# A change to a kernel

A Trainium2 kernel in Tile. Each change is traced through the code before it is run; then its result is given, and at the end why.

## The inputs

From the reference program:

~~~python
kernel_name = 'mk_perceiver_d2_seqx_r4_3895b4'
~~~

The reference program's inputs, by name, type and shape:

~~~text
x: float32 [64, 32, 256]
ctx_1024: float32 [64, 257, 256]
mask_SxS2_ik1: int32 [32, 257]
L0_xattn_Wq: float32 [256, 256]
L0_xattn_bq: float32 [256]
L0_xattn_Wk: float32 [256, 256]
L0_xattn_bk: float32 [256]
L0_xattn_Wv: float32 [256, 256]
L0_xattn_bv: float32 [256]
L0_attn_ln1_g: float32 [256]
L0_attn_ln1_b: float32 [256]
L0_attn_ln2_g: float32 [256]
L0_attn_ln2_b: float32 [256]
L0_attn_time_decay: float32 [256]
L0_attn_time_first: float32 [256]
L0_attn_tm_k: float32 [1, 1, 256]
L0_attn_tm_v: float32 [1, 1, 256]
L0_attn_tm_r: float32 [1, 1, 256]
L0_attn_Wk: float32 [256, 256]
L0_attn_Wv: float32 [256, 256]
L0_attn_Wr: float32 [256, 256]
L0_attn_Wo: float32 [256, 256]
L0_attn_cm_k: float32 [1, 1, 256]
L0_attn_cm_r: float32 [1, 1, 256]
L0_attn_Wck: float32 [1024, 256]
L0_attn_Wcr: float32 [256, 256]
L0_attn_Wcv: float32 [256, 1024]
L0_ffn_Wg: float32 [256, 8]
L0_ffn_We: float32 [8, 256, 256]
L0_ffn_be: float32 [8, 256]
L1_xattn_wq: float32 [256, 256]
L1_xattn_wk: float32 [128, 256]
L1_xattn_wv: float32 [128, 256]
L1_xattn_wo: float32 [256, 256]
L1_xattn_ln_gamma: float32 [256]
L1_xattn_ln_beta: float32 [256]
L1_attn_in_proj_w: float32 [1024, 256]
L1_attn_in_proj_b: float32 [1024]
L1_attn_conv_w: float32 [512, 1, 4]
L1_attn_conv_b: float32 [512]
L1_attn_x_proj_w: float32 [33, 512]
L1_attn_x_proj_b: float32 [33]
L1_attn_A_log: float32 [512, 16]
L1_attn_D: float32 [512]
L1_attn_out_proj_w: float32 [256, 512]
L1_attn_out_proj_b: float32 [256]
L1_attn_ln_gamma: float32 [256]
L1_attn_ln_beta: float32 [256]
L1_ffn_gate_w: float32 [8, 256]
L1_ffn_gate_b: float32 [8]
L1_ffn_rms_w: float32 [8]
L1_ffn_w1: float32 [8, 256, 512]
L1_ffn_b1: float32 [8, 512]
L1_ffn_w2: float32 [8, 512, 256]
L1_ffn_b2: float32 [8, 256]
~~~

## The kernel

This version passes the check below. Parts that the changes do not touch are left out, as marked.

~~~python
from contextlib import ExitStack
import concourse.bass as bass
import concourse.tile as tile
from concourse import mybir
from concourse.masks import make_identity
from concourse._compat import with_exitstack
F32 = mybir.dt.float32
BF16 = mybir.dt.bfloat16
I32 = mybir.dt.int32
AF = mybir.ActivationFunctionType
ALU = mybir.AluOpType
AX = mybir.AxisListType
P = 128
NB, T, S, D = 64, 32, 257, 256
NTOK = NB * T
NT = NTOK // P
NBLK = 4
BT = NTOK // NBLK
NEG = -1.0e9
BIG = -1.0e38
MAGIC = 12582912.0
LN_EPS = 1e-5
RMS_EPS = 1e-6
F32_EPS = 1.1920928955078125e-07
_CHAN = [
# ... lines 26 to 32 left out
    ("L1_ffn_b1", 32),
]
CHAN_AT, _n = {}, 0
for _name, _k in _CHAN:
    CHAN_AT[_name] = _n
    _n += _k
NCHAN = _n
class Ctx:
    def after(self, later, earlier):
        self.tc.add_manual_dep(
            later.ins, earlier.ins.name,
            mybir.DependencyInfo(mybir.DependencyClass.NoSync, mybir.DependencyReason.DATA), reason="order",
        )
def _consts(k):
    nc, c = k.nc, k.const
    k.ident = c.tile([P, P], F32, name="ident", tag="ident")
    make_identity(nc, k.ident)
    k.identb = c.tile([P, P], BF16, name="identb", tag="identb")
    nc.vector.tensor_copy(k.identb, k.ident)
    k.ones = c.tile([P, P], F32, name="ones", tag="ones")
    nc.gpsimd.memset(k.ones, 1.0)
    k.bmask = c.tile([P, 4], F32, name="bmask", tag="bmask")
    nc.vector.tensor_reduce(k.bmask, k.ident.rearrange("p (j n) -> p j n", n=32), AX.X, ALU.add)
    k.chan = c.tile([P, NCHAN], F32, name="chan", tag="chan")
    nc.scalar.dma_start(k.chan, k.i["chan"])
def _chan(k, name, j=0):
    at = CHAN_AT[name] + j
    return k.chan[:, at : at + 1]
def _rsqrt(k, out, in_, scale, eps):
    nc, n, f = k.nc, in_.shape[0], in_.shape[1]
    v = k.small.tile([P, 16], F32, name="rs_v", tag="rs_v")[:n, :f]
    r = k.small.tile([P, 16], F32, name="rs_r", tag="rs_r")[:n, :f]
    t = k.small.tile([P, 16], F32, name="rs_t", tag="rs_t")[:n, :f]
    nc.gpsimd.tensor_scalar(v, in_, scale, eps, ALU.mult, ALU.add)
    nc.scalar.activation(r, v, AF.Ln)
    nc.scalar.activation(r, r, AF.Exp, scale=-0.5)
    nc.gpsimd.tensor_tensor(t, r, r, ALU.mult)
    nc.gpsimd.tensor_tensor(t, t, v, ALU.mult)
    nc.gpsimd.tensor_scalar(t, t, -0.5, 1.5, ALU.mult, ALU.add)
    nc.gpsimd.tensor_tensor(out, r, t, ALU.mult)
def _stats(k, tiles, tag):
    nc = k.nc
    mv = k.small.tile([P, 4, 2], F32, name="mv", tag=f"mv{tag}")
    for j, t in enumerate(tiles):
        st = k.small.tile([P, 6], F32, name="st", tag="st")
        nc.vector.bn_stats(st, t)
        nc.vector.bn_aggr(mv[:, j, :], st)
    rstd = k.small.tile([P, 4], F32, name="rstd", tag=f"rstd{tag}")
    _rsqrt(k, rstd, mv[:, :, 1], 1.0, LN_EPS)
    return mv, rstd
def _norm(k, out, x, mv, rstd, j):
    k.nc.vector.tensor_scalar(out, x, mv[:, j, 0:1], rstd[:, j : j + 1], ALU.subtract, ALU.mult)
def _to_channels(k, tiles, evac, new=None):
    for c in range(2):
        ps = new([P, BT], "tps") if new else k.psa.tile([P, BT], F32, name="tps", tag="a")
        for j, t in enumerate(tiles):
            k.nc.tensor.transpose(ps[:, j * P : (j + 1) * P], t[:, c * P : (c + 1) * P], k.ident)
        evac(c, ps)
def _load_w(k, pool, name, nk, n, eng=None):
    t = pool.tile([P, nk, n], F32, name=f"w_{name}", tag=f"w_{name}")
    (eng or k.nc.sync).dma_start(t, k.i[name].rearrange("(k p) n -> p k n", p=P))
    return t
def stage0(k):
    nc, i = k.nc, k.i
    with ExitStack() as es:
        w = es.enter_context(k.tc.tile_pool(name="w0", bufs=1))
        blk = es.enter_context(k.tc.tile_pool(name="blk0", bufs=2))
        ld = es.enter_context(k.tc.tile_pool(name="ld0", bufs=2))
        wk = es.enter_context(k.tc.tile_pool(name="wk0", bufs=2))
        wq = _load_w(k, w, "L0_xattn_WqT", 2, D)
        wkk = _load_w(k, w, "L0_xattn_Wk", 2, D)
        wv = _load_w(k, w, "L0_xattn_WvT", 2, D)
        bv = w.tile([1, D], F32, name="bv", tag="bv")
        nc.scalar.dma_start(bv, i["L0_xattn_bv"])
        mask = w.tile([P, S], I32, name="mask", tag="mask")
        for j in range(4):
            nc.scalar.dma_start(mask[32 * j : 32 * j + 32, :], i["mask_SxS2_ik1"])
        off = w.tile([P, S], I32, name="off", tag="off")
        nc.vector.tensor_scalar(off, mask, 0.0, None, ALU.is_equal)
        neg = w.tile([P, S], F32, name="neg", tag="neg")
        nc.gpsimd.memset(neg, NEG)
        for b in range(NBLK):
            xs = k.x[4 * b : 4 * b + 4]
            mv, rstd = _stats(k, xs, "0")
            xn = []
            for j in range(4):
                t = wk.tile([P, D], F32, name="xn", tag="xn", bufs=4)
                _norm(k, t, xs[j], mv, rstd, j)
                xn.append(t)
            xnT = blk.tile([P, 2, BT], F32, name="xnT", tag="xnT", bufs=1)
            _to_channels(k, xn, lambda c, ps: nc.scalar.copy(xnT[:, c, :], ps))
            qT = blk.tile([P, 2, BT], F32, name="qT", tag="qT", bufs=1)
            for o in range(2):
                ps = k.psa.tile([P, BT], F32, name="qps", tag="a")
# ... lines 127 to 129 left out
            qk = blk.tile([P, 2, BT], F32, name="qk", tag="qk")
            for d in range(2):
                ps = k.psa.tile([P, BT], F32, name="qkps", tag="a")
# ... lines 133 to 135 left out
            qb = k.small.tile([P, 4], F32, name="qb", tag="qb")
            ps = k.psb.tile([P, 4], F32, name="qbps", tag="b")
# ... lines 138 to 144 left out
            for j in range(4):
                g = 4 * b + j
                cT = ld.tile([P, 2, 4, S], F32, name="cT", tag="cT")
                nc.sync.dma_start(cT, i["ctxT"][g])
                cn = ld.tile([P, 4, 2, D], F32, name="cn", tag="cn")
                for e in range(4):
                    nc.sync.dma_start(cn[:, e], i["ctx"][4 * g + e, 0 : 2 * P, :].rearrange("(m p) d -> p m d", p=P))
                cl = ld.tile([4, D], F32, name="cl", tag="cl")
                nc.sync.dma_start(cl, i["ctx"][4 * g : 4 * g + 4, 2 * P, :])
                _quant_ctx(k, g, cT, cn, cl, wk)
                sc = k.psa.tile([P, S], F32, name="sc", tag="a")
# ... lines 156 to 162 left out
                s = wk.tile([P, S], F32, name="s", tag="s")
                nc.vector.tensor_scalar(s, sc, qb[:, j : j + 1], None, ALU.add)
                nc.vector.copy_predicated(s, off, neg)
                nm = k.small.tile([P, 1], F32, name="nm", tag="nm")
                nc.vector.tensor_reduce(nm, s, AX.X, ALU.max, negate=True)
                sm = k.small.tile([P, 1], F32, name="sm", tag="sm")
                p = wk.tile([P, S], F32, name="p", tag="p")
                nc.scalar.activation(p, s, AF.Exp, bias=nm, accum_out=sm)
                rs = k.small.tile([P, 1], F32, name="rs", tag="rs")
                nc.vector.reciprocal(rs, sm)
                pl = k.small.tile([P, 4], F32, name="pl", tag="pl")
                nc.vector.tensor_scalar(pl, k.bmask, p[:, 2 * P : 2 * P + 1], None, ALU.mult)
                pt_ps = k.psb.tile([P, 3, P], F32, name="pt_ps", tag="b")
# ... lines 176 to 178 left out
                pt = wk.tile([P, 3, P], F32, name="pt", tag="pt")
                nc.scalar.copy(pt[:, 0:2, :], pt_ps[:, 0:2, :])
                nc.scalar.copy(pt[0:4, 2, :], pt_ps[0:4, 2, :])
                av_ps = k.psb.tile([P, D], F32, name="av_ps", tag="b")
# ... lines 183 to 187 left out
                av = wk.tile([P, D], F32, name="av", tag="av")
                nc.scalar.activation(av, av_ps, AF.Copy, scale=rs)
                avT_ps = k.psb.tile([P, 2, P], F32, name="avT_ps", tag="b")
                for c in range(2):
                    nc.tensor.transpose(avT_ps[:, c, :], av[:, c * P : (c + 1) * P], k.ident)
                avT = wk.tile([P, 2, P], F32, name="avT", tag="avT")
                nc.scalar.copy(avT, avT_ps)
                o_ps = k.psb.tile([P, D], F32, name="o_ps", tag="b")
# ... lines 196 to 199 left out
def _quant_ctx(k, g, cT, cn, cl, pool):
    nc = k.nc
    ss = k.small.tile([P, 9], F32, name="ss", tag="q_ss9")
    am = k.small.tile([P, 9], F32, name="am", tag="q_am9")
    nc.gpsimd.memset(ss[:, 8:9], float(D))
    nc.gpsimd.memset(am[:, 8:9], 1.0)
    for t in range(8):
        junk = pool.tile([P, D], F32, name="junk", tag="junk", bufs=1)
        nc.scalar.activation(junk, cn[:, t % 4, t // 4, :], AF.Square, accum_out=ss[:, t : t + 1])
    junk = pool.tile([P, D], F32, name="junk", tag="junk", bufs=1)
    nc.scalar.activation(junk[0:4], cl, AF.Square, accum_out=ss[0:4, 8:9])
    nc.vector.tensor_reduce(am[:, 0:8].rearrange("p (m e) -> p e m", m=2), cn, AX.X, ALU.max, apply_absolute_value=True)
    nc.vector.tensor_reduce(am[0:4, 8:9], cl, AX.X, ALU.max, apply_absolute_value=True)
    rr = k.small.tile([P, 9], F32, name="rr", tag="q_rr9")
    _rsqrt(k, rr, ss, 1.0 / D, RMS_EPS)
    sq = k.small.tile([P, 2, 9], F32, name="sq", tag="q_sq9")
    _steps(k, am, rr, sq[:, 0, :], sq[:, 1, :])
    nc.gpsimd.tensor_copy(k.cdq[:, 8 * g : 8 * g + 8], sq[:, 1, 0:8])
    nc.gpsimd.tensor_copy(k.dql[:, g : g + 1], sq[0:4, 1, 8:9])
    sqT_ps = k.psb.tile([18, P], F32, name="sqT_ps", tag="b")
    nc.tensor.transpose(sqT_ps, sq.rearrange("p a t -> p (a t)"), k.ident)
    sqT = pool.tile([18, P], F32, name="sqT", tag="sqT", bufs=2)
# ... lines 222 to 226 left out
    scb = pool.tile([P, 4, S], F32, name="scb", tag="scb", bufs=2)
    nc.sync.dma_start(scb, k.steps[g, 0].partition_broadcast(P))
    r = pool.tile([P, 2, 4, S], F32, name="r", tag="q_r", bufs=1)
    nc.gpsimd.tensor_tensor(r, cT, scb.unsqueeze(1).to_broadcast([P, 2, 4, S]), ALU.mult)
    cq = pool.tile([P, 2, 4, S], BF16, name="cq", tag="cq", bufs=2)
    nc.vector.tensor_scalar(cq, r, MAGIC, MAGIC, ALU.add, ALU.subtract)
    nc.sync.dma_start(k.cq[g], cq)
def _steps(k, am, rr, sc, dq):
    nc = k.nc
    nc.vector.tensor_tensor(am, am, rr, ALU.mult)
    nc.vector.tensor_scalar(am, am, 1e-5, None, ALU.max)
    nc.vector.tensor_scalar(dq, am, 1.0 / 127.0, None, ALU.mult)
    nc.vector.reciprocal(sc, am)
    nc.vector.tensor_scalar(sc, sc, 127.0, None, ALU.mult)
    nc.vector.tensor_tensor(sc, sc, rr, ALU.mult)
def _quant_rows(k, src, rr, ints, dq):
    nc = k.nc
    am = k.small.tile([P, 4], F32, name="am", tag="q_am")
    nc.vector.tensor_reduce(am, src, AX.X, ALU.max, apply_absolute_value=True)
    sc = k.small.tile([P, 4], F32, name="qsc", tag="q_sc")
    _steps(k, am, rr, sc, dq)
    for t in range(4):
        nc.vector.tensor_scalar(src[:, t, :], src[:, t, :], sc[:, t : t + 1], MAGIC, ALU.mult, ALU.add)
    nc.vector.tensor_scalar(ints, src, MAGIC, 127.0, ALU.subtract, ALU.min)
def _shift_mix(k, pool, hT, names):
    nc = k.nc
    d = pool.tile([P, 2, 16, T], F32, name="d", tag="mix", bufs=4)
# ... lines 254 to 260 left out
    for n in names:
        o = pool.tile([P, 2, 16, T], F32, name="mix", tag="mix", bufs=4)
        for c in range(2):
            nc.vector.scalar_tensor_tensor(o[:, c], d[:, c], _chan(k, n, c), hT[:, c, :, 0:T], ALU.mult, ALU.add)
        outs.append(o.rearrange("p c b t -> p c (b t)"))
    return outs
def stage1(k):
    nc, i = k.nc, k.i
    with ExitStack() as es:
        w = es.enter_context(k.tc.tile_pool(name="w1", bufs=1))
        u = es.enter_context(k.tc.tile_pool(name="u1", bufs=12))
        wk = es.enter_context(k.tc.tile_pool(name="wk1", bufs=1))
# ... lines 273 to 275 left out
        wdec = w.tile([P, 2], F32, name="wdec", tag="wdec")
        at = CHAN_AT["L0_attn_time_decay"]
        nc.scalar.activation(wdec, k.chan[:, at : at + 2], AF.Exp)
        nc.vector.tensor_scalar(wdec, wdec, -1.0, None, ALU.mult)
        at = CHAN_AT["L0_attn_time_first"]
        uw = w.tile([P, 2], F32, name="uw", tag="uw")
        nc.vector.tensor_tensor(uw, wdec, k.chan[:, at : at + 2], ALU.add)
        def padded(name, fill, shape=(16, T + 1)):
            t = w.tile([P, *shape], F32, name=name, tag=name)
            nc.gpsimd.memset(t, fill)
            return t
        wt, kp, e1b, e2b, e2bv = [], [], [], [], []
        for c in range(2):
# ... lines 289 to 295 left out
        def seq(t):
            return t.rearrange("p b t -> p (b t)")
        def new(name):
            return u.tile([P, 16, T], F32, name=name, tag="u")
        def new_p(name):
            return u.tile([P, 16, T + 1], F32, name=name, tag="u")
        def project(wname, xT, o):
            ps = k.psa.tile([P, 16, T], F32, name="prj", tag="a")
            for c in range(2):
                nc.tensor.matmul(
                    ps.rearrange("p b t -> p (b t)"), wT[wname][:, c, o * P : (o + 1) * P], xT[:, c, :],
                    start=c == 0, stop=c == 1,
                )
            return ps
        def norm_to(hT, xs, scales, g, b):
            def evac(c, ps):
                nc.scalar.activation(
                    hT[:, c, :, 1:], ps.rearrange("p (b t) -> p b t", t=T), AF.Identity,
                    bias=_chan(k, b, c), scale=_chan(k, g, c),
                )
            hn = []
            for j in range(4):
                t = wk.tile([P, D], F32, name="hn", tag="hn", bufs=4)
                nc.vector.tensor_scalar(t, xs[j], scales[0][:, j, 0:1], scales[1][:, j : j + 1], ALU.subtract, ALU.mult)
                hn.append(t)
            _to_channels(k, hn, evac)
        for b in range(NBLK):
            xs = k.x[4 * b : 4 * b + 4]
            mv, rstd = _stats(k, xs, "1")
            xn = []
            for j in range(4):
                t = wk.tile([P, D], F32, name="xn", tag="xn", bufs=6)
                nc.gpsimd.tensor_scalar(t, xs[j], mv[:, j, 0:1], rstd[:, j : j + 1], ALU.subtract, ALU.mult)
                xn.append(t)
            r2 = k.small.tile([P, 4], F32, name="r2", tag="r2")
            nc.vector.tensor_tensor(r2, rstd, rstd, ALU.mult)
            nc.vector.tensor_tensor(r2, r2, mv[:, :, 1], ALU.mult)
            _rsqrt(k, r2, r2, 1.0, LN_EPS)
            nc.vector.tensor_tensor(r2, r2, rstd, ALU.mult)
            hT = hTs[0]
            norm_to(hT, xs, (mv, r2), "L0_attn_ln1_g", "L0_attn_ln1_b")
            xk, xv, xr = _shift_mix(k, wk, hT, ["L0_attn_tm_k", "L0_attn_tm_v", "L0_attn_tm_r"])
            rw = wk.tile([P, 2, BT], F32, name="rw", tag="rw", bufs=1)
            for c in range(2):
# ... lines 340 to 351 left out
                for t, op, sign in ((e1bc, ALU.max, -1.0), (e2bc, ALU.min, 1.0)):
                    nc.vector.tensor_scalar(t[:, :, 1:], q, uw[:, c : c + 1], 0.0, ALU.subtract, op)
                    nc.scalar.activation(t[:, :, 1:], t[:, :, 1:], AF.Exp, scale=sign)
                nc.gpsimd.tensor_tensor(e2bvc[:, :, 1:], e2bc[:, :, 1:], v, ALU.mult)
                nc.vector.tensor_scalar(e1, q, 0.0, None, ALU.max)
                nc.vector.tensor_scalar(e2, q, 0.0, None, ALU.min)
                nc.scalar.activation(e1, e1, AF.Exp, scale=-1.0)
                nc.scalar.activation(e2, e2, AF.Exp)
                aa, bb = new_p("aa"), new_p("bb")
# ... lines 361 to 371 left out
            for j in range(4):
                ps = k.psb.tile([P, D], F32, name="wo", tag="b")
# ... lines 374 to 382 left out
            for j in range(4):
                ps = k.psa.tile([P, D], F32, name="cr", tag="a")
                for c in range(2):
                    nc.tensor.matmul(ps, xr[:, c, j * P : (j + 1) * P], wT["cr"][:, c, :], start=c == 0, stop=c == 1)
                sg = wk.tile([P, D], F32, name="sg", tag="sg", bufs=4)
                nc.scalar.activation(sg, ps, AF.Sigmoid)
                sgs.append(sg)
                cvs.append(k.psb.tile([P, D], F32, name="cv", tag="b"))
            def up(h):
                ps = k.psa.tile([P, BT], F32, name="ck", tag="a")
                for c in range(2):
                    nc.tensor.matmul(ps, wck[:, c, h * P : (h + 1) * P], xk[:, c, :], start=c == 0, stop=c == 1)
                kk = wk.tile([P, BT], F32, name="kk", tag="kk", bufs=3)
                nc.scalar.activation(kk, ps, AF.Relu)
                nc.gpsimd.tensor_tensor(kk, kk, kk, ALU.mult)
                return kk
            ahead = [up(0), up(1)]
            for h in range(8):
# ... lines 401 to 408 left out
def stage2(k):
    nc, i = k.nc, k.i
    E = 8
    with ExitStack() as es:
        w = es.enter_context(k.tc.tile_pool(name="w2", bufs=1))
        wk = es.enter_context(k.tc.tile_pool(name="wk2", bufs=2))
        wg = _load_w(k, w, "L0_ffn_Wg", 2, E)
        we = w.tile([P, 2, E, D], F32, name="we", tag="we")
        for c in range(2):
            nc.sync.dma_start(we[:, c], i["L0_ffn_We"][:, c * P : (c + 1) * P, :].rearrange("e p d -> p e d"))
        be = w.tile([E, D], F32, name="be", tag="be")
        nc.scalar.dma_start(be, i["L0_ffn_be"])
        before = w.tile([P, E, E], F32, name="before", tag="before")
# ... lines 422 to 424 left out
        for b in range(NBLK):
            xs = k.x[4 * b : 4 * b + 4]
            mv, rstd = _stats(k, xs, "2")
            xn = []
            for j in range(4):
                t = wk.tile([P, D], F32, name="xn", tag="xn", bufs=8)
                _norm(k, t, xs[j], mv, rstd, j)
                xn.append(t)
            xT = wk.tile([P, 2, BT], F32, name="xT", tag="xT")
            _to_channels(k, xn, lambda c, ps: nc.scalar.copy(xT[:, c, :], ps))
            lg = k.psb.tile([P, 4, E], F32, name="lg", tag="b")
# ... lines 436 to 438 left out
            def rows(name):
                return k.small.tile([P, 4], F32, name=name, tag=name)
            def over(t):
                return t.unsqueeze(2).to_broadcast([P, 4, E])
            mx, sm = rows("mx"), rows("sm")
            pr = wk.tile([P, 4, E], F32, name="pr", tag="pr")
# ... lines 445 to 452 left out
            gt = wk.tile([P, 4, E, E], F32, name="gt", tag="gt")
            eq = wk.tile([P, 4, E, E], F32, name="eq", tag="eq")
# ... lines 455 to 458 left out
            rank = wk.tile([P, 4, E], F32, name="rank", tag="rank")
# ... lines 460 to 465 left out
            gT_ps = k.psb.tile([P, BT], F32, name="gT_ps", tag="b")
            for j in range(4):
                nc.tensor.transpose(gT_ps[0:E, j * P : (j + 1) * P], pr[:, j, :], k.ident)
            gT = wk.tile([E, BT], F32, name="gT", tag="gT")
            nc.scalar.copy(gT, gT_ps[0:E, :])
            for j in range(4):
                r = slice(j * P, (j + 1) * P)
                ps = k.psb.tile([P, D], F32, name="beps", tag="b")
                nc.tensor.matmul(ps, gT[:, r], be, start=True, stop=True)
                nc.vector.tensor_tensor(xs[j], ps, xs[j], ALU.add)
                for e in range(0, E, 2):
                    ps = k.psa.tile([P, 2, D], F32, name="weps", tag="a")
# ... lines 478 to 483 left out
def _weights_quant(k, w, wk):
# ... lines 485 to 487 left out
    for n in ("L1_xattn_wqT", "L1_xattn_wkvT", "L1_xattn_woT"):
        raw[n] = wk.tile([P, 2, D], F32, name=f"raw_{n}", tag=f"raw_{n}", bufs=1)
        nc.sync.dma_start(raw[n], i[n].rearrange("(k p) n -> p k n", p=P))
    sums = wk.tile([P, 4], F32, name="wsums", tag="wsums")
    for j, (_, n, lo, hi) in enumerate(parts):
        nc.vector.tensor_reduce(sums[:, j : j + 1], raw[n][:, :, lo:hi], AX.XY, ALU.add, apply_absolute_value=True)
    tot = k.ps.tile([P, 4], F32, name="wtot", tag="s")
    nc.tensor.matmul(tot, k.ones, sums, start=True, stop=True)
    mw = w.tile([P, 4], F32, name="mw", tag="mw")
    for j, (_, n, lo, hi) in enumerate(parts):
        nc.vector.tensor_scalar(mw[:, j : j + 1], tot[:, j : j + 1], 1.0 / ((hi - lo) * D), 1e-5, ALU.mult, ALU.max)
    sc = wk.tile([P, 4], F32, name="wsc", tag="wsc")
    nc.vector.reciprocal(sc, mw)
    wb = {n: w.tile([P, 2, D], BF16, name=f"b_{n}", tag=f"b_{n}") for n in raw}
    for j, (_, n, lo, hi) in enumerate(parts):
        r = wk.tile([P, 2, D], F32, name="wr", tag="wr")[:, :, 0 : hi - lo]
        nc.vector.tensor_scalar(r, raw[n][:, :, lo:hi], sc[:, j : j + 1], MAGIC, ALU.mult, ALU.add)
        nc.vector.tensor_scalar(r, r, MAGIC, 1.0, ALU.subtract, ALU.min)
        nc.vector.tensor_scalar(wb[n][:, :, lo:hi], r, -1.0, None, ALU.max)
    return wb["L1_xattn_wqT"], wb["L1_xattn_wkvT"], wb["L1_xattn_woT"], mw
def _stage3(k, w, tmp):
    nc, i = k.nc, k.i
    wq, wkv, wo, mw = _weights_quant(k, w, tmp)
    gamma = w.tile([P, D], F32, name="gamma3", tag="gamma3")
    beta = w.tile([P, D], F32, name="beta3", tag="beta3")
    nc.scalar.dma_start(gamma, i["L1_xattn_ln_gamma"].partition_broadcast(P))
    nc.scalar.dma_start(beta, i["L1_xattn_ln_beta"].partition_broadcast(P))
    half = w.tile([P, 2], F32, name="half", tag="half")
    nc.vector.tensor_reduce(half, k.ident.rearrange("p (i l d) -> p l i d", l=2, d=16), AX.XY, ALU.add)
    sel = w.tile([P, T], F32, name="sel", tag="sel")
    nc.vector.tensor_reduce(sel, k.ident.rearrange("p (l n g) -> p n l g", l=2, g=2), AX.XY, ALU.add)
    lgm = w.tile([P, 2, 2], F32, name="lgm", tag="lgm")
    nc.vector.tensor_reduce(lgm, k.ident.rearrange("p (l n g) -> p l g n", l=2, g=2), AX.X, ALU.add)
    diag = w.tile([4, 4, 32], F32, name="diag", tag="diag")
    nc.vector.tensor_copy(diag, k.ident[0:4, 0:4].unsqueeze(2).to_broadcast([4, 4, 32]))
    pick = w.tile([4, 4, 4], F32, name="pick", tag="pick")
    nc.vector.tensor_copy(pick, k.ident[0:4, 0:4].unsqueeze(2).to_broadcast([4, 4, 4]))
    qsc = w.tile([P, 1], F32, name="qsc", tag="qsc")
    nc.vector.tensor_tensor(qsc, mw[:, 0:1], mw[:, 1:2], ALU.mult)
    nc.vector.tensor_scalar(qsc, qsc, 0.25, None, ALU.mult)
    def ps(shape, name, dt=F32):
        return k.ps.tile(shape, dt, name=name, tag="s")
    def block(b):
        xs = k.x[4 * b : 4 * b + 4]
        mv, rstd = _stats(k, xs, "3")
        xn = k.wk3.tile([P, 4, D], F32, name="xn3", tag="xn3", bufs=1)
        for j in range(4):
            _norm(k, xn[:, j, :], xs[j], mv, rstd, j)
        rr = k.small.tile([P, 4], F32, name="rr", tag="q_rr")
        nc.vector.tensor_tensor(rr, rstd, rstd, ALU.mult)
        nc.vector.tensor_tensor(rr, rr, mv[:, :, 1], ALU.mult)
        _rsqrt(k, rr, rr, 1.0, RMS_EPS)
        xq = k.wk3.tile([P, 4, D], BF16, name="xq", tag="xq")
        dq = k.small.tile([P, 4], F32, name="dq", tag="dq")
        _quant_rows(k, xn, rr, xq, dq)
        nc.vector.tensor_scalar(dq, dq, qsc, None, ALU.mult)
        o4 = k.wk3.tile([P, 4, 4, 2, 2, 16], F32, name="o4", tag="o4", bufs=1)
        for j in range(4):
            tile3(b, j, xq, dq, o4)
        ot = [o4[:, j].rearrange("p i l g d -> p (i l g d)") for j in range(4)]
        mv, rstd = _stats(k, ot, "3b")
        y = k.wk3.tile([P, 4, D], F32, name="y3", tag="xn3", bufs=1)
        for j in range(4):
            _norm(k, y[:, j, :], ot[j], mv, rstd, j)
        nc.gpsimd.tensor_tensor(y, y, gamma.unsqueeze(1).to_broadcast([P, 4, D]), ALU.mult)
        nc.gpsimd.tensor_tensor(y, y, beta.unsqueeze(1).to_broadcast([P, 4, D]), ALU.add)
        ss = k.small.tile([P, 4], F32, name="ss", tag="q_ss")
        for j in range(4):
            junk = k.wk3.tile([P, D], F32, name="junk", tag="junk", bufs=1)
            nc.scalar.activation(junk, y[:, j, :], AF.Square, accum_out=ss[:, j : j + 1])
        rr = k.small.tile([P, 4], F32, name="rr", tag="q_rr")
        _rsqrt(k, rr, ss, 1.0 / D, RMS_EPS)
        yq = k.wk3.tile([P, 4, D], BF16, name="yq", tag="xq")
        dy = k.small.tile([P, 4], F32, name="dy", tag="dq")
        _quant_rows(k, y, rr, yq, dy)
        nc.vector.tensor_scalar(dy, dy, mw[:, 3:4], None, ALU.mult)
        for j in range(4):
            yqT_ps = ps([P, 2, P], "yqT_ps", BF16)
            for c in range(2):
                nc.tensor.transpose(yqT_ps[:, c, :], yq[:, j, c * P : (c + 1) * P], k.identb)
            yqT = k.wk3.tile([P, 2, P], BF16, name="yqT", tag="xqT")
            nc.scalar.copy(yqT, yqT_ps)
            wo_ps = ps([P, D], "wo_ps")
            for c in range(2):
                nc.tensor.matmul(wo_ps, yqT[:, c, :], wo[:, c, :], start=c == 0, stop=c == 1)
            nc.vector.scalar_tensor_tensor(xs[j], wo_ps, dy[:, j : j + 1], xs[j], ALU.mult, ALU.add)
    def tile3(b, j, xq, dq, o4):
        g = 4 * b + j
        cq = k.wk3.tile([P, 2, 4, S], BF16, name="cq3", tag="cq3")
        nc.sync.dma_start(cq, k.cq[g])
        kb = k.wk3.tile([P, 4, S], F32, name="kb", tag="kb", bufs=1)
        nc.sync.dma_start(kb, k.steps[g, 1].partition_broadcast(P))
        xqT_ps = ps([P, 2, P], "xqT_ps", BF16)
        for c in range(2):
            nc.tensor.transpose(xqT_ps[:, c, :], xq[:, j, c * P : (c + 1) * P], k.identb)
        xqT = k.wk3.tile([P, 2, P], BF16, name="xqT", tag="xqT")
        nc.scalar.copy(xqT, xqT_ps)
        q_ps = ps([P, D], "q_ps")
        for c in range(2):
            nc.tensor.matmul(q_ps, xqT[:, c, :], wq[:, c, :], start=c == 0, stop=c == 1)
        q = k.wk3.tile([P, D], F32, name="q", tag="q", bufs=1)
# ... lines 589 to 592 left out
        qm = k.wk3.tile([P, 4, 2, T, 2], F32, name="qm", tag="qm")
# ... lines 594 to 598 left out
        vr = k.wk3.tile([4, P], F32, name="vr", tag="vr", bufs=1)
        nc.scalar.activation(vr, vr_ps, AF.Copy, scale=k.dql[:, g : g + 1])
        vl_ps = ps([4, 4, P], "vl_ps")
        for e in range(4):
            nc.tensor.matmul(vl_ps[:, e, :], pick[:, e, :], vr, start=True, stop=True)
        vl = k.wk3.tile([4, 4, P], F32, name="vl", tag="vl", bufs=1)
        nc.vector.tensor_tensor(vl, vl_ps, diag.rearrange("i j c -> i (j c)").unsqueeze(1).to_broadcast([4, 4, P]), ALU.mult)
        oT_ps = k.pso.tile([P, 4, 2, 2 * T], F32, name="oT_ps", tag="o")
        sm = k.small.tile([P, 4, 4], F32, name="sm", tag="sm3")
        last_of = None
        v = None
        for e in range(4):
# ... lines 611 to 613 left out
            kT = k.wk3.tile([P, S], F32, name="kT", tag="kT", bufs=3)
            nc.vector.tensor_tensor(kT, kT_ps, kb[:, e, :], ALU.mult)
            if e % 2 == 0:
# ... lines 617 to 624 left out
                v = k.wk3.tile([P, 2, 2, P], F32, name="v", tag="v")
                nc.scalar.copy(v, v_ps)
            p = k.wk3.tile([P, 4, S], F32, name="p", tag="p")
            nm = k.small.tile([P, 4], F32, name="nm", tag="nm3")
# ... lines 629 to 636 left out
            pl = k.wk3.tile([4, P], F32, name="pl", tag="pl")
            nc.scalar.copy(pl, pl_ps)
            pts = []
            for m in range(2):
# ... lines 641 to 643 left out
                pt = k.wk3.tile([P, 4, P], F32, name="pt", tag="pt", bufs=3)
# ... lines 645 to 647 left out
                else:
                    nc.scalar.activation(pt, pt_ps, AF.Copy, scale=k.cdq[:, at : at + 1])
                pts.append(pt)
            ob = oT_ps[:, e].rearrange("p l q -> p (l q)")
# ... lines 652 to 661 left out
        rs = k.small.tile([P, 4, 4], F32, name="rs", tag="rs3")
        nc.vector.reciprocal(rs, sm)
        nc.vector.tensor_scalar(rs, rs, mw[:, 2:3], None, ALU.mult)
        rsm = k.small.tile([P, 4, 4, 4], F32, name="rsm", tag="rsm", bufs=2)
# ... lines 666 to 675 left out
        rt = k.small.tile([P, 2, 4, 2], F32, name="rt", tag="rt3")
        nc.scalar.copy(rt.rearrange("p g i l -> p l g i"), rt_ps)
        od = k.wk3.tile([P, 4 * T, 2], F32, name="od", tag="od", bufs=1)
# ... lines 679 to 687 left out
        )
    return block
def _stage4(k, w, wk):
    nc, i = k.nc, k.i
    N, C = 16, 4
# ... lines 693 to 695 left out
    bx = w.tile([2 * N, 1], F32, name="bx", tag="bx")
    nc.scalar.dma_start(bx, i["L1_attn_x_proj_b"][0 : 2 * N, :])
    bdt = w.tile([P, 1], F32, name="bdt", tag="bdt")
    nc.scalar.dma_start(bdt, i["L1_attn_x_proj_b"][2 * N, :].partition_broadcast(P))
    bout = w.tile([1, D], F32, name="bout", tag="bout")
    nc.scalar.dma_start(bout, i["L1_attn_out_proj_b"])
    gamma = w.tile([P, D], F32, name="gamma4", tag="gamma4")
    beta = w.tile([P, D], F32, name="beta4", tag="beta4")
    nc.scalar.dma_start(gamma, i["L1_attn_ln_gamma"].partition_broadcast(P))
    nc.scalar.dma_start(beta, i["L1_attn_ln_beta"].partition_broadcast(P))
    A = w.tile([P, C, N], F32, name="A", tag="A")
# ... lines 707 to 709 left out
    wdt = w.tile([P, C, P], F32, name="wdt", tag="wdt")
    nc.vector.tensor_copy(wdt, wx[:, :, 2 * N : 2 * N + 1].to_broadcast([P, C, P]))
    xpads = []
    for n in range(2):
        xpads.append(w.tile([P, 16, T + 3], F32, name=f"xpad{n}", tag=f"xpad{n}"))
        nc.gpsimd.memset(xpads[n][:, :, 0:3], 0.0)
    def ph(shape, name):
        return k.psh.tile(shape, F32, name=name, tag="h")
    def tmp(shape, name):
        return wk.tile(shape, F32, name=name, tag="t4", bufs=4)
    def block(b):
        xs = k.x[4 * b : 4 * b + 4]
        mv, rstd = _stats(k, xs, "4")
        xn = []
        for j in range(4):
            t = wk.tile([P, D], F32, name="xn4", tag="xn4", bufs=4)
            _norm(k, t, xs[j], mv, rstd, j)
            xn.append(t)
        xT = wk.tile([P, 2, BT], F32, name="xT4", tag="xT4")
        _to_channels(k, xn, lambda c, ps: nc.scalar.copy(xT[:, c, :], ps), ph)
        def project(o):
            ps = ph([P, BT], "inps")
            for c in range(2):
                nc.tensor.matmul(ps, win[:, c, o * P : (o + 1) * P], xT[:, c, :], start=c == 0, stop=c == 1)
            return ps
        xc = wk.tile([P, C, 16, T], F32, name="xc", tag="xc", bufs=1)
        for c in range(C):
# ... lines 737 to 754 left out
        rows = k.dram.tile([2 * N, BT], F32, name="rows", tag="rows", bufs=2)
# ... lines 756 to 759 left out
        dt = wk.tile([P, BT], F32, name="dt", tag="dt")
        e_, u_, l_ = (tmp([P, BT], n) for n in ("e_", "u_", "l_"))
        nc.scalar.activation(dt, dt_ps, AF.Identity, bias=bdt)
        nc.scalar.activation(e_, dt_ps, AF.Abs, bias=bdt)
        nc.scalar.activation(e_, e_, AF.Exp, scale=-1.0)
        nc.vector.tensor_scalar(u_, e_, 1.0, None, ALU.add)
        nc.scalar.activation(l_, u_, AF.Ln)
        nc.vector.scalar_tensor_tensor(e_, u_, 1.0, e_, ALU.subtract, ALU.subtract)
        nc.scalar.activation(u_, l_, AF.Exp, scale=-1.0)
        nc.vector.tensor_tensor(e_, e_, u_, ALU.mult)
        nc.vector.tensor_tensor(l_, l_, e_, ALU.subtract)
        nc.vector.scalar_tensor_tensor(dt, dt, 0.0, l_, ALU.max, ALU.add)
        dtx = wk.tile([P, C, BT], F32, name="dtx", tag="dtx", bufs=1)
# ... lines 773 to 775 left out
        for c in range(C):
            nc.scalar.activation(y[:, c, :], y[:, c, :], AF.Copy, scale=_chan(k, "L1_attn_D", c))
        bc_rows = rows.rearrange("(two n) t -> n two t", two=2)
        for n in range(N):
            bc = wk.tile([P, 2, BT], F32, name="bc", tag="bc", bufs=2)
            nc.sync.dma_start(bc, bc_rows[n].partition_broadcast(P))
            for c2 in range(0, C, 2):
                g = wk.tile([P, 2, BT], F32, name="g", tag="g", bufs=3)
                nc.gpsimd.tensor_tensor(g, dtx[:, c2 : c2 + 2], bc[:, 0:1, :].to_broadcast([P, 2, BT]), ALU.mult)
                hc = wk.tile([P, 2, BT], F32, name="hc", tag="hc", bufs=2)
                for c in range(2):
                    h = ph([P, BT], "h")
                    nc.scalar.activation(h, dt, AF.Exp, scale=A[:, c2 + c, n : n + 1])
                    nc.vector.tensor_tensor_scan(h, h, g[:, c, :], 0.0, ALU.mult, ALU.add)
                    nc.vector.tensor_tensor(hc[:, c, :], h, bc[:, 1, :], ALU.mult)
# ... lines 791 to 794 left out
            nc.gpsimd.tensor_tensor(y[:, c], y[:, c], zs, ALU.mult)
        for j in range(4):
            _norm(k, xn[j], xs[j], mv, rstd, j)
            ps = ph([P, D], "outps")
            for c in range(C):
                nc.tensor.matmul(ps, y[:, c, j * P : (j + 1) * P], wout[:, c, :], start=c == 0, stop=False)
            nc.tensor.matmul(ps, k.ones[0:1, :], bout, start=False, stop=True)
            nc.vector.tensor_tensor(xn[j], ps, xn[j], ALU.add)
        mv, rstd = _stats(k, xn, "4b")
        for j in range(4):
            _norm(k, xn[j], xn[j], mv, rstd, j)
            nc.gpsimd.tensor_tensor(xn[j], xn[j], gamma, ALU.mult)
            nc.gpsimd.tensor_tensor(xs[j], xs[j], beta, ALU.add)
            nc.gpsimd.tensor_tensor(xs[j], xs[j], xn[j], ALU.add)
    return block
def _stage5(k, w, wk, out):
    nc, i = k.nc, k.i
    E, H = 8, 4
    wg = _load_w(k, w, "L1_ffn_gate_wT", 2, E)
    bg = w.tile([1, E], F32, name="bg", tag="bg")
    nc.scalar.dma_start(bg, i["L1_ffn_gate_b"])
    rms = w.tile([P, E], F32, name="rms", tag="rms")
    nc.scalar.dma_start(rms, i["L1_ffn_rms_w"].partition_broadcast(P))
    b2 = w.tile([E, D], F32, name="b2", tag="b2")
    nc.scalar.dma_start(b2, i["L1_ffn_b2"])
    w1d = i["L1_ffn_w1"].rearrange("e (c p) h -> e p c h", p=P)
    w2d = i["L1_ffn_w2"].rearrange("e (q p) d -> e p q d", p=P)
    def ps(shape, name):
        return k.ps.tile(shape, F32, name=name, tag="s")
    bs_ps = ps([P, 2], "bs_ps")
    for o in range(2):
        nc.tensor.matmul(bs_ps[:, o : o + 1], b2[:, o * P : (o + 1) * P], k.ones[0:E, 0:1], start=True, stop=True)
    b2s = w.tile([P, 2], F32, name="b2s", tag="b2s")
    nc.vector.tensor_copy(b2s, bs_ps)
    def block(b):
        xs = k.x[4 * b : 4 * b + 4]
        mv, rstd = _stats(k, xs, "5")
        xn = []
        for j in range(4):
            t = wk.tile([P, D], F32, name="xn5", tag="xn5", bufs=3)
            _norm(k, t, xs[j], mv, rstd, j)
            xn.append(t)
        xT = wk.tile([P, 2, BT], F32, name="xT5", tag="xT5", bufs=1)
        _to_channels(k, xn, lambda c, ps: nc.scalar.copy(xT[:, c, :], ps), ps)
        lg_ps = ps([P, 4, E], "lg_ps")
        for j in range(4):
            nc.tensor.matmul(lg_ps[:, j, :], k.ones[0:1, :], bg, start=True, stop=False)
            for c in range(2):
                nc.tensor.matmul(lg_ps[:, j, :], xT[:, c, j * P : (j + 1) * P], wg[:, c, :], start=False, stop=c == 1)
        def rows(name):
            return k.small.tile([P, 4], F32, name=name, tag=name)
        def over(t):
            return t.unsqueeze(2).to_broadcast([P, 4, E])
        lg = k.small.tile([P, 4, E], F32, name="lg", tag="lg", bufs=1)
        sq = k.small.tile([P, 4, E], F32, name="sq", tag="sq", bufs=1)
        nc.vector.tensor_copy(lg, lg_ps)
        nc.vector.tensor_tensor(sq, lg, lg, ALU.mult)
        ms, mx, gt, gn = rows("ms"), rows("mx"), rows("gt"), rows("gn")
        nc.vector.tensor_reduce(ms, sq, AX.X, ALU.add)
        _rsqrt(k, ms, ms, 1.0 / E, F32_EPS)
        nc.vector.tensor_tensor(lg, lg, over(ms), ALU.mult)
        nc.vector.tensor_tensor(lg, lg, rms.unsqueeze(1).to_broadcast([P, 4, E]), ALU.mult)
        nc.vector.tensor_reduce(mx, lg, AX.X, ALU.max)
        nc.vector.tensor_tensor(lg, lg, over(mx), ALU.subtract)
        nc.scalar.activation(lg, lg, AF.Exp, scale=2.0)
        nc.vector.tensor_reduce(gt, lg, AX.X, ALU.add)
        nc.vector.reciprocal(gt, gt)
        nc.vector.tensor_scalar(gn, gt, 1e-6, None, ALU.add)
        nc.vector.reciprocal(gn, gn)
        nc.vector.tensor_tensor(gt, gt, gn, ALU.mult)
        acc = [k.psacc.tile([P, BT], F32, name="acc", tag="acc") for _ in range(2)]
        w1, w2 = {}, {}
        def up(h):
            e, q = divmod(h, H)
            if q == 0:
                w1[e] = wk.tile([P, 2, H * P], F32, name="w1", tag="w1")
                w2[e] = wk.tile([P, H, D], F32, name="w2", tag="w2")
                nc.sync.dma_start(w1[e], w1d[e])
                nc.sync.dma_start(w2[e], w2d[e])
            u = ps([P, BT], "up")
            for c in range(2):
                nc.tensor.matmul(u, w1[e][:, c, q * P : (q + 1) * P], xT[:, c, :], start=c == 0, stop=c == 1)
            t = wk.tile([P, BT], F32, name="hid", tag="hid", bufs=3)
            nc.scalar.activation(t, u, AF.Gelu, bias=_chan(k, "L1_ffn_b1", h))
            return t
        def down(h, t):
            e, q = divmod(h, H)
            for o in range(2):
                nc.tensor.matmul(acc[o], w2[e][:, q, o * P : (o + 1) * P], t, start=h == 0, stop=h == E * H - 1)
        ahead = [up(0), up(1)]
        for h in range(E * H):
            down(h, ahead.pop(0))
            if h + 2 < E * H:
                ahead.append(up(h + 2))
        res = []
        for o in range(2):
            t = wk.tile([P, BT], F32, name="res", tag="hid", bufs=3)
            nc.scalar.activation(t, acc[o], AF.Identity, bias=b2s[:, o : o + 1])
            res.append(t)
        for j in range(4):
            rT = ps([P, D], "rT")
            for o in range(2):
                nc.tensor.transpose(rT[:, o * P : (o + 1) * P], res[o][:, j * P : (j + 1) * P], k.ident)
            t = wk.tile([P, D], F32, name="o5", tag="xn5", bufs=3)
            nc.vector.scalar_tensor_tensor(t, rT, gt[:, j : j + 1], xs[j], ALU.mult, ALU.add)
            nc.sync.dma_start(out[(4 * b + j) * P : (4 * b + j + 1) * P, :], t)
    return block
def layer1(k, out):
    with ExitStack() as es:
        def pool(name, bufs, **kw):
            return es.enter_context(k.tc.tile_pool(name=name, bufs=bufs, **kw))
        psum = dict(space=bass.MemoryType.PSUM)
        k.psh, k.psacc, k.pso, k.ps = pool("psh", 2, **psum), pool("psacc", 2, **psum), pool("pso", 1, **psum), pool("ps", 3, **psum)
        w3, w4, w5 = pool("w3", 1), pool("w4", 1), pool("w5", 1)
        with k.tc.tile_pool(name="tmp3", bufs=1) as tmp:
            s3 = _stage3(k, w3, tmp)
        k.wk3, wk4, wk5 = pool("wk3", 2), pool("wk4", 2), pool("wk5", 2)
        s4, s5 = _stage4(k, w4, wk4), _stage5(k, w5, wk5, out)
        s3(0)
        for b in range(NBLK):
            if b + 1 < NBLK:
                s3(b + 1)
            s4(b)
            if b:
                s5(b - 1)
        s5(NBLK - 1)
@with_exitstack
def perceiver_kernel(ctx: ExitStack, tc: tile.TileContext, i: dict, out: bass.AP):
    nc = tc.nc
    k = Ctx()
    k.tc, k.nc, k.i = tc, nc, i
    k.const = ctx.enter_context(tc.tile_pool(name="const", bufs=1))
    k.small = ctx.enter_context(tc.tile_pool(name="small", bufs=3))
    xpool = ctx.enter_context(tc.tile_pool(name="x", bufs=1))
    k.dram = ctx.enter_context(tc.tile_pool(name="dram", bufs=1, space=bass.MemoryType.DRAM))
    k.x = []
    for t in range(NT):
        xt = xpool.tile([P, D], F32, name=f"x{t}", tag=f"x{t}")
        nc.sync.dma_start(xt, i["x"][t * P : (t + 1) * P, :])
        k.x.append(xt)
    _consts(k)
    k.cq = k.dram.tile([NT, P, 2, 4, S], BF16, name="cq", tag="cq")
    k.steps = k.dram.tile([NT, 2, 4, S], F32, name="steps", tag="steps")
    k.cdq = k.const.tile([P, 8 * NT], F32, name="cdq", tag="cdq")
    k.dql = k.const.tile([4, NT], F32, name="dql", tag="dql")
    with ExitStack() as es:
        k.psa = es.enter_context(tc.tile_pool(name="psa", bufs=4, space=bass.MemoryType.PSUM))
        k.psb = es.enter_context(tc.tile_pool(name="psb", bufs=4, space=bass.MemoryType.PSUM))
        stage0(k)
        stage1(k)
        stage2(k)
    layer1(k, out)
def _layouts(inputs):
    import numpy as np
    a = {n: np.asarray(v) for n, v in inputs.items()}
    c = np.ascontiguousarray
    ctx = a["ctx_1024"]
    o = {
        "x": a["x"].reshape(NTOK, D),
        "ctx": ctx,
        "ctxT": ctx.reshape(NT, 4, S, 2, P).transpose(0, 4, 3, 1, 2),
        "mask_SxS2_ik1": a["mask_SxS2_ik1"],
        "L0_xattn_WqT": a["L0_xattn_Wq"].T,
        "L0_xattn_Wk": a["L0_xattn_Wk"],
        "L0_xattn_WvT": a["L0_xattn_Wv"].T,
        "L0_xattn_bv": a["L0_xattn_bv"][None, :],
    }
    for n in ("Wg", "We", "be"):
        o[f"L0_ffn_{n}"] = a[f"L0_ffn_{n}"]
    o["L1_xattn_wqT"] = a["L1_xattn_wq"].reshape(8, 2, 16, D).transpose(3, 1, 0, 2).reshape(D, D)
    o["L1_xattn_wkvT"] = np.concatenate([a["L1_xattn_wk"], a["L1_xattn_wv"]]).T
    o["L1_xattn_woT"] = a["L1_xattn_wo"].T
    for n in ("L1_xattn_ln_gamma", "L1_xattn_ln_beta", "L1_attn_ln_gamma", "L1_attn_ln_beta", "L1_attn_A_log"):
        o[n] = a[n]
    for n in ("in_proj", "x_proj", "out_proj"):
# ... lines 970 to 980 left out
    o["chan"] = np.concatenate([a[n].reshape(m, P).T for n, m in _CHAN], axis=1)
    return {n: c(v) for n, v in o.items()}
def kernel(**inputs):
    import concourse.bacc as bacc
# ... lines 985 to 987 left out
    for name, a in _layouts(inputs).items():
        arrays[f"in_{name}_dram"] = a
        args[name] = nc.dram_tensor(f"in_{name}_dram", a.shape, mybir.dt.from_np(a.dtype), kind="ExternalInput").ap()
    out = nc.dram_tensor("out_0_dram", (NTOK, D), F32, kind="ExternalOutput").ap()
    with tile.TileContext(nc) as tc:
        perceiver_kernel(tc, args, out)
    r = run_bass_kernel_spmd(nc, [arrays], core_ids=[0])
    return r.results[0]["out_0_dram"].reshape(NB, T, D)
~~~

## The check

Each version is built for the chip and then run in the instruction-level simulator with its race detector on. The run must end, and the outputs must be finite and agree with the reference within bounds. A version can fail by a data race, a semaphore race, a deadlock, NaN or inf, wrong values, a read of memory that it has not written, or a refusal by the build. The simulator fills memory that was never written with NaN and refuses most reads of bytes that still belong to an earlier tile. Tile gives a tile its slot at its first write; tiles of one tag take their slots in the order in which the code first writes them, while other ready work may be reordered; a deadlock over slots is found when the kernel is built.

## Change 1, to the kernel above

~~~diff
--- before.py
+++ after.py
@@ -58,11 +58,11 @@
 def _chan(k, name, j=0):
     at = CHAN_AT[name] + j
     return k.chan[:, at : at + 1]
-def _rsqrt(k, out, in_, scale, eps):
+def _rsqrt(k, out, in_, scale, eps, tag="0"):
     nc, n, f = k.nc, in_.shape[0], in_.shape[1]
-    v = k.small.tile([P, 16], F32, name="rs_v", tag="rs_v")[:n, :f]
-    r = k.small.tile([P, 16], F32, name="rs_r", tag="rs_r")[:n, :f]
-    t = k.small.tile([P, 16], F32, name="rs_t", tag="rs_t")[:n, :f]
+    v = k.small.tile([P, f], F32, name="rs_v", tag=f"rs_v{tag}")[:n]
+    r = k.small.tile([P, f], F32, name="rs_r", tag=f"rs_r{tag}")[:n]
+    t = k.small.tile([P, f], F32, name="rs_t", tag=f"rs_t{tag}")[:n]
     nc.gpsimd.tensor_scalar(v, in_, scale, eps, ALU.mult, ALU.add)
     nc.scalar.activation(r, v, AF.Ln)
     nc.scalar.activation(r, r, AF.Exp, scale=-0.5)
@@ -74,11 +74,11 @@
     nc = k.nc
     mv = k.small.tile([P, 4, 2], F32, name="mv", tag=f"mv{tag}")
     for j, t in enumerate(tiles):
-        st = k.small.tile([P, 6], F32, name="st", tag="st")
+        st = k.small.tile([P, 6], F32, name="st", tag=f"st{tag}")
         nc.vector.bn_stats(st, t)
         nc.vector.bn_aggr(mv[:, j, :], st)
     rstd = k.small.tile([P, 4], F32, name="rstd", tag=f"rstd{tag}")
-    _rsqrt(k, rstd, mv[:, :, 1], 1.0, LN_EPS)
+    _rsqrt(k, rstd, mv[:, :, 1], 1.0, LN_EPS, tag)
     return mv, rstd
 def _norm(k, out, x, mv, rstd, j):
     k.nc.vector.tensor_scalar(out, x, mv[:, j, 0:1], rstd[:, j : j + 1], ALU.subtract, ALU.mult)
@@ -536,7 +536,7 @@
         rr = k.small.tile([P, 4], F32, name="rr", tag="q_rr")
         nc.vector.tensor_tensor(rr, rstd, rstd, ALU.mult)
         nc.vector.tensor_tensor(rr, rr, mv[:, :, 1], ALU.mult)
-        _rsqrt(k, rr, rr, 1.0, RMS_EPS)
+        _rsqrt(k, rr, rr, 1.0, RMS_EPS, "3r")
         xq = k.wk3.tile([P, 4, D], BF16, name="xq", tag="xq")
         dq = k.small.tile([P, 4], F32, name="dq", tag="dq")
         _quant_rows(k, xn, rr, xq, dq)
@@ -556,7 +556,7 @@
             junk = k.wk3.tile([P, D], F32, name="junk", tag="junk", bufs=1)
             nc.scalar.activation(junk, y[:, j, :], AF.Square, accum_out=ss[:, j : j + 1])
         rr = k.small.tile([P, 4], F32, name="rr", tag="q_rr")
-        _rsqrt(k, rr, ss, 1.0 / D, RMS_EPS)
+        _rsqrt(k, rr, ss, 1.0 / D, RMS_EPS, "3r")
         yq = k.wk3.tile([P, 4, D], BF16, name="yq", tag="xq")
         dy = k.small.tile([P, 4], F32, name="dy", tag="dq")
         _quant_rows(k, y, rr, yq, dy)
@@ -820,7 +820,7 @@
     w1d = i["L1_ffn_w1"].rearrange("e (c p) h -> e p c h", p=P)
     w2d = i["L1_ffn_w2"].rearrange("e (q p) d -> e p q d", p=P)
     def ps(shape, name):
-        return k.ps.tile(shape, F32, name=name, tag="s")
+        return k.psu.tile(shape, F32, name=name, tag="u")
     bs_ps = ps([P, 2], "bs_ps")
     for o in range(2):
         nc.tensor.matmul(bs_ps[:, o : o + 1], b2[:, o * P : (o + 1) * P], k.ones[0:E, 0:1], start=True, stop=True)
@@ -831,7 +831,7 @@
         mv, rstd = _stats(k, xs, "5")
         xn = []
         for j in range(4):
-            t = wk.tile([P, D], F32, name="xn5", tag="xn5", bufs=3)
+            t = wk.tile([P, D], F32, name="xn5", tag="xn5", bufs=4)
             _norm(k, t, xs[j], mv, rstd, j)
             xn.append(t)
         xT = wk.tile([P, 2, BT], F32, name="xT5", tag="xT5", bufs=1)
@@ -851,7 +851,7 @@
         nc.vector.tensor_tensor(sq, lg, lg, ALU.mult)
         ms, mx, gt, gn = rows("ms"), rows("mx"), rows("gt"), rows("gn")
         nc.vector.tensor_reduce(ms, sq, AX.X, ALU.add)
-        _rsqrt(k, ms, ms, 1.0 / E, F32_EPS)
+        _rsqrt(k, ms, ms, 1.0 / E, F32_EPS, "5r")
         nc.vector.tensor_tensor(lg, lg, over(ms), ALU.mult)
         nc.vector.tensor_tensor(lg, lg, rms.unsqueeze(1).to_broadcast([P, 4, E]), ALU.mult)
         nc.vector.tensor_reduce(mx, lg, AX.X, ALU.max)
@@ -895,7 +895,7 @@
             rT = ps([P, D], "rT")
             for o in range(2):
                 nc.tensor.transpose(rT[:, o * P : (o + 1) * P], res[o][:, j * P : (j + 1) * P], k.ident)
-            t = wk.tile([P, D], F32, name="o5", tag="xn5", bufs=3)
+            t = wk.tile([P, D], F32, name="o5", tag="xn5", bufs=4)
             nc.vector.scalar_tensor_tensor(t, rT, gt[:, j : j + 1], xs[j], ALU.mult, ALU.add)
             nc.sync.dma_start(out[(4 * b + j) * P : (4 * b + j + 1) * P, :], t)
     return block
@@ -903,8 +903,9 @@
     with ExitStack() as es:
         def pool(name, bufs, **kw):
             return es.enter_context(k.tc.tile_pool(name=name, bufs=bufs, **kw))
+        k.small = pool("small1", 2)
         psum = dict(space=bass.MemoryType.PSUM)
-        k.psh, k.psacc, k.pso, k.ps = pool("psh", 2, **psum), pool("psacc", 2, **psum), pool("pso", 1, **psum), pool("ps", 3, **psum)
+        k.psh, k.ps, k.pso, k.psu, k.psacc = (pool(n, bufs, **psum) for n, bufs in (("psh", 2), ("ps", 2), ("pso", 1), ("psu", 1), ("psacc", 2)))
         w3, w4, w5 = pool("w3", 1), pool("w4", 1), pool("w5", 1)
         with k.tc.tile_pool(name="tmp3", bufs=1) as tmp:
             s3 = _stage3(k, w3, tmp)
@@ -924,7 +925,6 @@
     k = Ctx()
     k.tc, k.nc, k.i = tc, nc, i
     k.const = ctx.enter_context(tc.tile_pool(name="const", bufs=1))
-    k.small = ctx.enter_context(tc.tile_pool(name="small", bufs=3))
     xpool = ctx.enter_context(tc.tile_pool(name="x", bufs=1))
     k.dram = ctx.enter_context(tc.tile_pool(name="dram", bufs=1, space=bass.MemoryType.DRAM))
     k.x = []
@@ -938,6 +938,7 @@
     k.cdq = k.const.tile([P, 8 * NT], F32, name="cdq", tag="cdq")
     k.dql = k.const.tile([4, NT], F32, name="dql", tag="dql")
     with ExitStack() as es:
+        k.small = es.enter_context(tc.tile_pool(name="small0", bufs=3))
         k.psa = es.enter_context(tc.tile_pool(name="psa", bufs=4, space=bass.MemoryType.PSUM))
         k.psb = es.enter_context(tc.tile_pool(name="psb", bufs=4, space=bass.MemoryType.PSUM))
         stage0(k)
~~~

### Trace

1. The hunks, in order.
- `_rsqrt` gains `tag="0"`; its tiles become `[P, f]` under `rs_v{tag}`, `rs_r{tag}` and `rs_t{tag}`, sliced `[:n]`.
- `_stats` uses `st{tag}` and passes its tag on.
- The two direct `_rsqrt` calls in stage 3's `block` pass `"3r"`.
- Stage 5's `ps` takes from `k.psu`, tag `u`.
- `xn5` and `o5` (tag `xn5`) go from 3 to 4 slots.
- Stage 5's direct `_rsqrt` passes `"5r"`.
- `layer1` opens `small1` with 2 slots, and PSUM pools psh 2, ps 2, pso 1, psu 1, psacc 2.
- The kernel-wide `small` goes; `small0`, with 3 slots, opens beside `psa`.

2. New names. Is `k.small` set before each use? `_consts(k)` runs earlier and uses only `k.const`; `k.cdq` and `k.dql` also come from `k.const`. `stage0(k)` follows `k.small = es.enter_context(...)`. In `layer1` the reassignment precedes `_stage3`, and `_stats` reads `k.small` at call time, so blocks take from `small1`. No small tile of stages 0 to 2 is read in layer 1: what crosses is `k.x`, `k.cq`, `k.steps`, `k.cdq`, `k.dql`, none of them from `small`. `k.psu` is bound before `_stage5(k, w5, wk5, out)` allocates `bs_ps`. The generator yields five pools for five names, in the matching order.

3. Shapes in `_rsqrt`. For `mv[:, :, 1]`, f = 4, so `v` is [128, 4]; for `ss` in `_quant_ctx`, f = 9. Under tag `0` both widths occur in `small0`. A tag's slots are sized to its largest tile, 9 floats = 36 bytes, so a 9-wide tile does not overrun. `v` is written by the gpsimd `tensor_scalar`, `r` by the Ln activation and `t` by the first multiply, each over the full [n, f] before it is read. No unwritten column is read. All operands remain SBUF tiles, which matters because the Trainium skill page on PSUM bars GpSimd from PSUM.

4. In-place calls: `_rsqrt(k, rr, rr, 1.0, RMS_EPS, "3r")`. `in_` is read only into `v`; the last line writes `out` from `r` and `t`. The alias is harmless.

5. PSUM banks. Before: 2 + 2 + 1 + 3 = 8. After: 2 + 2 + 1 + 1 + 2 = 8. The Trainium skill's PSUM page gives 8 banks of 2 KiB per partition. The largest `u` tile, `[P, BT]`, is 512 floats = 2048 bytes, one bank. It fits exactly.

6. Stage 5 on one slot. Does `_to_channels` deadlock? For c = 0, `tps` takes the slot and needs four transposes, of `xn[0]` to `xn[3]`, then the scalar copy. For c = 1 the next `tps` cannot be written until that copy is done. Every `xn` tile is still wanted by c = 1. With three `xn5` slots `xn[3]` would need `xn[0]` released, which needs the c = 1 transpose, which needs the one bank, which waits on `xn[3]`: a cycle. The diff has `bufs=4`, so the four tiles are resident together and c = 0 finishes. The old code could survive three because c = 1 had a second bank in which to transpose `xn[0]` early. The cycle is cut by `bufs=4`.

7. Remaining uses of `u`. `lg_ps` is filled by 4 x 3 matmuls and freed by `nc.vector.tensor_copy(lg, lg_ps)`. Then `up(0)`: two matmuls, Gelu into `hid` slot 0, freed. `up(1)` waits on that Gelu and fills `hid` slot 1. At h = 0, `down(0)` reads slot 0, and `up(2)` takes the bank after Gelu 1 and `hid` slot 2. At h = 15, `up(17)` needs the bank after Gelu 16 and the `hid` slot of tile 14, whose `down(14)` lies earlier. At h = 31 there is no new `up`. Each `u` is emptied by its own Gelu, which needs no later `u`. So only speed is lost.

8. Tail of stage 5. `res` takes two `hid` slots, whose earlier readers are finished downs. `rT` j = 0 is drained into `o5` before `rT` j = 1. `o5` takes `xn5` slots after the block's `xn` transposes, which precede everything here; the output DMA releases them for the next block. `bs_ps` is drained by `tensor_copy(b2s, bs_ps)` before the first `tps`. Nothing holds the bank while waiting for it.

9. Stage 3 on two `ps` slots. `wtot` is read by the `mw` lines and then released. In `block`, `yqT_ps` is copied to `yqT`, then `wo_ps` is drained by the vector op: at most two live. In `tile3`, `xqT_ps` is copied before `q_ps`; `vr` drains `vr_ps` before `vl_ps`; `kT` drains `kT_ps`, `v` drains `v_ps`, `pl` drains `pl_ps`, and each `pt` drains `pt_ps`. `rt` drains `rt_ps`. The long-lived `oT_ps` has its own `pso` bank. Some `tile3` lines between these are left out, including the score tiles and the end of the tile; the printed lines show no set of three that must coexist.

10. Slots of `small1`, 3 down to 2. `mv4` and `rstd4` live from the start of `s4(b)` to its final `_norm`: one per block, so s4(0) and s4(1) fill slots 0 and 1, and s4(2) reuses slot 0 after s4(0)'s reads. `q_rr` gets two tiles per block; the first ends in `_quant_rows` of `xq`, before the second is needed, and the next block reuses its slot. `dq` and `dy` share a tag; `dq` ends with the four `tile3` calls. `st3` has four tiles per call, each consumed at once by `bn_aggr`. `nm3` is one per e. Could separate stages block each other over these? The `rs_*` and `st` tags were common to all stages before and are now per stage, so less is shared. No tag printed here needs three.

11. Lifetime of pools. `small0` opens first in its ExitStack and closes last, after `psa` and `psb`; `small1` opens before layer 1's other pools. Address reuse between them is ordered by tile-access tracking and releases, and the fresh `mv`, `st` and `rs` tiles are written before read.

12. Space. `small0` drops all layer 1 tags; its additions on the printed lines are `rs_*1`, `rs_*2`, `st1`, `st2`, a few hundred bytes. In layer 1 the stage 0 to 2 tags go and two slots replace three, against 21 narrow `rs` tags, the separate `st` tags and one extra `xn5` slot of 256 x 4 = 1024 bytes. The growth is small or negative; the total cannot be formed from the lines printed.

13. Forecast. No fault follows from the printed lines. The riskiest new access is the second `tps` write into the only `u` bank, closed by `tag="xn5", bufs=4` letting the first one complete and be evacuated. What remains open is whether an unprinted part of `tile3` needs three `s` banks at once. A pass is expected.

Verdict before the run: it passes the check (chance of passing: 89 in 100).

### Result

The version passed the check.

## Why change 1 passed

A near version deadlocked:

~~~text
DeadlockException: Deadlock detected!
Tile w1_9876 (needed by I-9878, InstDMACopy from kernel.py::872) is waiting for a slot of tag 'w1' (without tag= or offset=, a tile's tag is its name) of pool 'wk5' (bufs=2); all of that tag's slots are held by w1_9814, w1_9844.
Tile w2_9877 (needed by I-9879, InstDMACopy from kernel.py::873) is waiting for a slot of tag 'w2' (without tag= or offset=, a tile's tag is its name) of pool 'wk5' (bufs=2); all of that tag's slots are held by w2_9815, w2_9845.
Tile tps_9764 (needed by I-9765, InstMatmult from kernel.py::89) is waiting for a slot of tag 'u' of pool 'psu' (bufs=1); all of that tag's slots are held by tps_9758.
[cut]
~~~

From that version to this one:

~~~diff
--- before.py
+++ after.py
@@ -832,5 +832,5 @@
         xn = []
         for j in range(4):
-            t = wk.tile([P, D], F32, name="xn5", tag="xn5", bufs=3)
+            t = wk.tile([P, D], F32, name="xn5", tag="xn5", bufs=4)
             _norm(k, t, xs[j], mv, rstd, j)
             xn.append(t)
@@ -896,5 +896,5 @@
             for o in range(2):
                 nc.tensor.transpose(rT[:, o * P : (o + 1) * P], res[o][:, j * P : (j + 1) * P], k.ident)
-            t = wk.tile([P, D], F32, name="o5", tag="xn5", bufs=3)
+            t = wk.tile([P, D], F32, name="o5", tag="xn5", bufs=4)
             nc.vector.scalar_tensor_tensor(t, rT, gt[:, j : j + 1], xs[j], ALU.mult, ALU.add)
             nc.sync.dma_start(out[(4 * b + j) * P : (4 * b + j + 1) * P, :], t)
~~~

The place most likely to break is stage 5's `_to_channels`, because its `ps` now comes from `psu`, one bank under tag `u`. The c = 0 `tps` needs transposes of all four `xn` tiles. Each `xn` tile is read again at c = 1, and the c = 1 `tps` cannot take the bank until the first is copied out.

With `tag="xn5", bufs=3`, the fourth `xn` waits for the first to be released. That release waits for the c = 1 transpose, which waits for the bank, which waits for the fourth `xn`. With `bufs=4` all four tiles are resident, c = 0 completes, and the copy frees the bank.

The near version differs only in these slot counts. Its message names `tps_9764`, waiting for tag `u` held by `tps_9758`: very likely the c = 1 tile behind the c = 0 tile. The `xn5` line is not among those shown, so that half of the cycle comes from the code. The `w1` and `w2` waits are likely consequences: both slots hold experts whose matmuls need `xT`.

The original kernel had three slots in `xn5` too, but `k.ps` with three banks let c = 1 begin early and release the first tile. The rule is the task's: slots are given at first write, in code order within a tag.

The trace in hindsight. The forecast was right. Step 6 decided it: it derived the three-slot cycle from the code and closed it with `bufs=4`, and the near version's message agrees on the `u` wait. No step that the verdict rests on is false. Step 10 is loose in two places. The last `_norm` of `s4(b)` reads the `4b` pair, so `mv4` and `rstd4` end earlier, at the `_norm(k, xn[j], xs[j], mv, rstd, j)` of the out-projection loop. And the `rs_*` tags are not wholly per stage: stage 1's `_rsqrt(k, r2, r2, 1.0, LN_EPS)` keeps the default tag `0`, which it shares with stage 0 in `small0`. Neither changes the slot counts.

Recounted: 8 PSUM banks before and after, `[P, BT]` is 2048 bytes, `lg_ps` takes 4 x 3 matmuls, layer 1 has 7 rsqrt tags and so 21 narrow ones.

Step 9 rested on left-out lines of `tile3`; the pass settles that two `ps` slots build and run. Step 10's two-slot `small1` and step 12's unformed space total are likewise settled for this build. Nothing here was run on a chip.

To carry over. When a PSUM pool shrinks to one bank, check every loop that fills several tiles of that tag from shared inputs: if one fill needs all the inputs and a later fill reads them all again, their tag needs as many slots as there are inputs.
